# A change to a kernel

A Trainium2 kernel in raw Bass. Each change is traced through the code before it is run; then its result is given, and at the end why.

## The inputs

From the reference program:

~~~python
kernel_name = 'mk_xattn_ffn_d2_seqx_r4_63d3e3'
~~~

The reference program's inputs, by name, type and shape:

~~~text
x: float32 [4, 512, 256]
ctx_1024: float32 [4, 512, 256]
mask_Bx1xSxS2_ik0: int32 [4, 1, 512, 512]
L0_xattn_W_Q: float32 [256, 256]
L0_xattn_W_K: float32 [256, 256]
L0_xattn_W_V: float32 [256, 256]
L0_xattn_W_O: float32 [256, 256]
L0_ffn_ln1_g: float32 [256]
L0_ffn_ln1_b: float32 [256]
L0_ffn_ln2_g: float32 [256]
L0_ffn_ln2_b: float32 [256]
L0_ffn_wq: float32 [256, 256]
L0_ffn_bq: float32 [256]
L0_ffn_wk: float32 [256, 256]
L0_ffn_bk: float32 [256]
L0_ffn_wv: float32 [256, 256]
L0_ffn_bv: float32 [256]
L0_ffn_wo: float32 [256, 256]
L0_ffn_bo: float32 [256]
L0_ffn_gate_w: float32 [256, 8]
L0_ffn_gate_b: float32 [8]
L0_ffn_w1: float32 [8, 256, 1024]
L0_ffn_b1: float32 [8, 1024]
L0_ffn_w2: float32 [8, 1024, 256]
L0_ffn_b2: float32 [8, 256]
L1_xattn_Wq: float32 [256, 256]
L1_xattn_bq: float32 [256]
L1_xattn_Wk: float32 [256, 256]
L1_xattn_bk: float32 [256]
L1_xattn_Wv: float32 [256, 256]
L1_xattn_bv: float32 [256]
L1_xattn_Wo: float32 [256, 256]
L1_xattn_bo: float32 [256]
L1_ffn_Wg: float32 [256, 256]
L1_ffn_bg: float32 [256]
L1_ffn_We: float32 [8, 256, 256]
L1_ffn_be: float32 [8, 256]
~~~

## The kernel

This version passes the check below. Parts that the changes do not touch are left out, as marked.

~~~python
from contextlib import ExitStack
import numpy as np
import concourse.bass as bass
from concourse import mybir
F32 = mybir.dt.float32
BF16 = mybir.dt.bfloat16
I32 = mybir.dt.int32
U32 = mybir.dt.uint32
ALU = mybir.AluOpType
ACT = mybir.ActivationFunctionType
AX = mybir.AxisListType
P = 128
B, S, D, H = 4, 512, 256, 16
# ... lines 14 to 41 left out
class Memory:
    def __init__(self, nc, ctx):
        def sb(name, shape, dt=F32):
            return ctx.enter_context(nc.sbuf_tensor(name, shape, dt))
# ... lines 46 to 210 left out
        self.cut = sig("cut", CUTS)
# ... lines 212 to 287 left out
    if t == 0:
        dve.wait_ge(a.mask_loaded.sem, a.mask_loaded.at(b, 16))
    dve.tensor_scalar(a.mem.mbS[:, t, :], a.mem.mint[:, t, :], 0.0, MASKED, ALU.is_equal,
                      ALU.mult).then_inc(a.mbS_ready.sem, 1)
    dve.wait_ge(a.mbS_ready.sem, a.mbS_ready.at(b, t + 1))
def project_vector(dve, a):
    mem = a.mem
    ps = mem.ps
    last = a.norms - 1
    def statistics_first(b):
        if b:
            dve.wait_ge(a.aggr[0].sem, a.aggr[0].at(b - 1, T))
        for t in range(T):
            dve.bn_stats(mem.stats[:, t, :], mem.x[:, b, t, :]).then_inc(a.stat[0].sem, 1)
        for t in range(T):
            dve.wait_ge(a.stat[0].sem, a.stat[0].at(b, t + 1))
            dve.bn_aggr(mem.mv_in[:, b, t, :], mem.stats[:, t, :]).then_inc(a.aggr[0].sem, 1)
    def normalise_first(b):
        wait_alone(dve, a.scale[0].sem, a.scale[0].at(b, 2), a.passed["dve"])
        if type(b) is not int or b:
            dve.wait_ge(a.hT_ps.sem, a.hT_ps.at(b))
        for t in range(T):
            dve.tensor_scalar(mem.hn[:, t, :], mem.x[:, b, t, :], mem.mv_in[:, b, t, 0:1], mem.rstd_in[:, b, t:t + 1],
                              ALU.subtract, ALU.mult).then_inc(a.first_norm.sem, 1)
    def statistics(b):
        for t in range(T):
            if a.norms == 2:
                dve.wait_ge(a.first_norm.sem, a.first_norm.at(b, t + 1))
            src = mem.x[:, b, t, :] if a.norms == 1 else mem.hn[:, t, :]
            dve.bn_stats(mem.stats[:, t, :], src).then_inc(a.stat[last].sem, 1)
        for t in range(T):
            wait_alone(dve, a.stat[last].sem, a.stat[last].at(b, t + 1), a.passed["dve"])
            dve.bn_aggr(mem.mv[:, t, :], mem.stats[:, t, :]).then_inc(a.aggr[last].sem, 1)
    def normalise(b):
        wait_alone(dve, a.scale[last].sem, a.scale[last].at(b, 2), a.passed["dve"])
        if a.norms == 1 and (type(b) is not int or b):
            dve.wait_ge(a.hT_ps.sem, a.hT_ps.at(b))
        for t in range(T):
            src = mem.x[:, b, t, :] if a.norms == 1 else mem.hn[:, t, :]
            dve.tensor_scalar(mem.hn[:, t, :], src, mem.mv[:, t, 0:1], mem.rstd[:, t:t + 1],
                              ALU.subtract, ALU.mult).then_inc(a.hn_ready.sem, 1)
    def values(b, k):
        dve.wait_ge(a.v_ps.sem, a.v_ps.at(b, k + 1))
        for t in range(2):
            out = mem.v[:, b, :, 2 * k + t, :]
            got = ps[:, 6 + k, t * D:(t + 1) * D].rearrange("p (g d) -> p g d", g=NG)
            if a.rows is None:
                ins = dve.tensor_copy(out, got)
            else:
                row = mem.rows[:, a.rows, :].rearrange("p (g d) -> p g d", g=NG)
                ins = dve.tensor_tensor(out, got, row, ALU.add)
        ins.then_inc(a.v_ready.sem, 1)
    def rest(b, n):
        dve.wait_ge(a.hi.sem, a.hi.at(b, n + 1))
        dve.wait_ge(a.lo.sem, a.lo.at(b, n - 1))
        dve.scalar_tensor_tensor(mem.res[n % 2], ps[:, 2 + n, :], bias_of(a, n), mem.parts[n][:, 0, :],
                                 ALU.add, ALU.subtract).then_inc(a.r1.sem, 1)
    def body(b, ahead):
        if not a.cross:
            if ahead is not None:
                normalise_first(ahead)
                statistics(ahead)
            values(b, 0)
            if ahead is not None:
                normalise(ahead)
            values(b, 1)
        else:
            values(b, 0)
            values(b, 1)
        if ahead is None:
            if a.masked:
                for t in range(T):
                    mask_for_maxima(dve, a, 0, t)
            early_maxima(dve, a, 0)
        for n in range(QK):
            rest(b, n)
            if a.cross and ahead is not None:
                if n == 0:
                    statistics(ahead)
                if n == 1:
# ... lines 368 to 374 stand in the diff
        if a.norms == 2:
            for b in range(early):
                if b == early - 1:
                    dve.wait_ge(before.x_done.sem, before.x_done.at(early))
                statistics_first(b)
            dve.wait_ge(a.aggr[0].sem, a.aggr[0].at(early))
            normalise_first(0)
        statistics(0)
    def begin():
        normalise(0)
    def rest_of_batches():
        for sem, value in a.rest:
            dve.wait_ge(sem, value)
        if a.norms == 2:
            dve.wait_ge(a.aggr[1].sem, a.aggr[1].at(1))
            for b in range(early, B):
                statistics_first(b)
            dve.wait_ge(a.aggr[0].sem, a.aggr[0].at(B))
        each_batch(dve, body)
    return start, begin, rest_of_batches
def project_gpsimd(pool, a):
    mem = a.mem
    last = a.norms - 1
    def scale_first(b):
        pool.wait_ge(a.aggr[0].sem, a.aggr[0].at(b, T))
        pool.tensor_scalar(mem.var_in[:, b, :], mem.mv_in[:, b, :, 1], EPS, None, ALU.add).then_inc(a.scale[0].sem, 1)
        pool.wait_ge(a.scale[0].sem, a.scale[0].at(b, 1))
        pool.tensor_tensor(mem.rstd_in[:, b, :], mem.var_in[:, b, :], mem.neghalf[:, :], ALU.pow)\
            .then_inc(a.scale[0].sem, 1)
    def scale(b):
        wait_alone(pool, a.aggr[last].sem, a.aggr[last].at(b, T), a.passed["pool"])
        pool.tensor_scalar(mem.var[:, :], mem.mv[:, :, 1], EPS, None, ALU.add).then_inc(a.scale[last].sem, 1)
        pool.wait_ge(a.scale[last].sem, a.scale[last].at(b, 1))
        pool.tensor_tensor(mem.rstd[:, :], mem.var[:, :], mem.neghalf[:, :], ALU.pow).then_inc(a.scale[last].sem, 1)
    def third(b, n):
        pool.wait_ge(a.midp.sem, a.midp.at(b, n + 1))
        pool.tensor_tensor(mem.parts[n][:, 2, :], mem.res[n % 2], mem.parts[n][:, 1, :],
                           ALU.subtract).then_inc(a.lo.sem, 1)
    def body(b, ahead):
        for n in range(QK):
            if n == 0 and ahead is not None:
                scale(ahead)
            third(b, n)
    if a.norms == 2:
        for b in range(B - 1):
            scale_first(b)
    scale(0)
    if a.norms == 2:
        scale_first(B - 1)
    if a.fresh:
        ones_beside(pool, a)
    each_batch(pool, body)
def ones_beside(pool, a):
    mem = a.mem
    pool.wait_ge(a.scale[-1].sem, 2)
    for s in range(NG):
        pool.memset(mem.kst[s][ROWS:P, :, :], 1.0).then_inc(a.preset.sem, 1)
    pool.wait_ge(a.preset.sem, NG)
    for g in range(2):
        pool.memset(mem.vg[g][:, :, :, DK + 1:VW], 0.0).then_inc(a.preset.sem, 1)
        pool.memset(mem.vg[g][:, :, :, DK:DK + 1], 1.0).then_inc(a.preset.sem, 1)
def project_scalar(act, a):
    mem = a.mem
    ps = mem.ps
    def tokens(b, odd):
        hT = tokens_of(a, odd)
        for c in range(C):
            act.wait_ge(a.hT_ps.sem, a.hT_ps.at(b, c + 1))
            if c == 0 and (type(b) is not int or b):
                act.wait_ge(a.qk_ps.sem, a.qk_ps.at(b if a.cross else b - 1))
            if a.affine is None:
                ins = act.activation(hT[:, c, :], ps[:, c, :], ACT.Copy)
            else:
                g, s = a.affine + c, a.affine + C + c
                ins = act.activation(hT[:, c, :], ps[:, c, :], ACT.Identity, bias=mem.cols[:, s:s + 1],
                                     scale=mem.cols[:, g:g + 1])
            ins.then_inc(a.hT_ready.sem, 1)
    def context(b):
        for c in range(C):
            act.wait_ge(a.cT_ps.sem, a.cT_ps.at(b, c + 1))
# ... lines 455 to 480 left out
    def begin():
        act.sem_inc(a.hT_ready.sem, a.hT_ready.lead)
        if a.cross:
            act.sem_inc(a.cT_ready.sem, a.cT_ready.lead)
        if a.cross:
            context(0)
        else:
            tokens(0, 0)
# ... lines 489 to 522 left out
            ins.then_inc(a.v_ps.sem, 1)
        for n in range(QK):
            if ahead is None and n < UNITS // EACH:
                early_scores(pe, a, n)
            if n == C:
                if a.q_loaded is not None:
                    pe.wait_ge(*a.q_loaded)
                pe.wait_ge(a.hT_ready.sem, a.hT_ready.at(b, C))
            src = hT if of_query(n) else kv
            pe.wait_ge(a.lo.sem, a.lo.at(b - 1, n + 1))
            for c in range(C):
                ins = pe.matmul(ps[:, 2 + n, :], a.w[:, 0 if of_query(n) else 1, c, (n % C) * P:(n % C + 1) * P],
                                src[:, c, :], start=(c == 0), stop=(c == C - 1))
            ins.then_inc(a.qk_ps.sem, 1)
            if a.cross and ahead is not None:
                if n == 0:
                    turn_tokens(b)
                if n == QK - 2:
                    turn_context(ahead)
            if n == QK - 2 and not a.cross and ahead is not None:
                turn_tokens(ahead)
    def begin():
        if a.cross:
            pe.sem_inc(a.cT_ps.sem, a.cT_ps.lead)
        pe.sem_inc(a.qk_ps.sem, a.qk_ps.lead)
        pe.sem_inc(a.v_ready.sem, a.v_ready.lead)
        pe.sem_inc(a.lo.sem, a.lo.lead)
        if a.cross:
            turn_context(0)
        else:
            turn_tokens(0)
    return begin, lambda: each_pair(pe, body)
def project_sync(sp, a):
    mem = a.mem
    def context(b):
        if a.cross:
            sp.wait_ge(a.cT_ps.sem, a.cT_ps.at(b))
            sp.dma_start(mem.cin[:, :, :], a.dram["ctx"][b]).then_inc(a.c_loaded.sem, 16)
    def parts(b, n):
        half = slice((n % C) * P, (n % C + 1) * P)
        out = a.dram["q" if of_query(n) else "k"][b, half, :, :]
        sp.wait_ge(a.lo.sem, a.lo.at(b, n + 1))
        runs = ((0, 3), (3, 5), (5, 6))
        for i, (r0, r1) in enumerate(runs):
            if of_query(n):
                src = mem.parts[n][:, 0:r1 - r0, :]
            else:
                src = mem.parts[n][:, i:i + 1, :].to_broadcast([P, r1 - r0, S])
            sp.dma_start(out[:, r0:r1, :], src).then_inc(a.stored[n].sem, 16)
    def body(b, second):
        for n in range(QK):
            if n == QK - 1 and second is not None:
                context(second)
            parts(b, n)
    def begin():
        for n in range(QK):
            sp.sem_inc(a.stored[n].sem, a.stored[n].lead)
        context(0)
    def rest_of_batches():
        context(1)
        if a.masked:
            load_mask(sp, a, 0)
        with sp.Fori(0, B - 2) as b:
            body(b, b + 2)
        for n in range(QK):
            sp.wait_ge(a.stored[n].sem, a.stored[n].at(1))
        load_stacks(sp, a, 0, 0)
        load_stacks(sp, a, 0, 1)
        body(B - 2, None)
        body(B - 1, None)
    return begin, rest_of_batches
UNITS = T * HG
ROUND = NG * UNITS
LEAD = UNITS + 12
CUTS = 4
QUOTIENT, STEPS = 3, 2
DEEP = 3
ST, SB = 0, DEEP
OB = 2 * DEEP
MISC = OB + 1
# ... lines 603 to 609 stand in the diff
M_STEP, TURN_STEP = 8, 12
OUT_TURNS = (3, 5)
OUT_TILES = ((2, 3), (2, 4), (3, 3), (3, 4))
def before(b, n):
    n -= DEEP
    if n < 0:
        b = b - 1
        n = max(m for m in range(ROUND) if m % DEEP == (n + DEEP) % DEEP)
    return NG * b + n // UNITS, n % UNITS
def led(G, g, u):
    n = LEAD + u
    more = n // UNITS
    return (G + more, (g + more) % NG, n % UNITS) if type(G) is not int or G + more < B * NG else None
def led_bank(n):
    return SB + n % ROUND % DEEP
def attend_sync(sp, a, meanwhile, then=None):
    mem = a.mem
    def shift(b, g):
        G = NG * b + g
        sp.wait_ge(a.m_sb.sem, a.m_sb.at(G, 1))
        sp.dma_start(mem.qst[g][ROWS:KROWS, :, :], mem.mT[:, :]).then_inc(a.shift[g].sem, 16)
    def body(b, first, last):
        for g in range(NG):
            G = NG * b + g
            ahead = (b, g + 2) if g < 2 else (b + 1, g - 2)
            if not (last and g >= 2):
                if not (first and g < 2):
                    sp.wait_ge(a.st_ps.sem, a.st_ps.at(G - 1))
                load_stacks(sp, a, *ahead)
            if a.self_block and g == OUT_TILES[-1][0] and not first:
                store(b - 1)
            if not (last and g == NG - 1):
                shift(*((b, g + 1) if g < NG - 1 else (b + 1, 0)))
            if a.masked and g == 0 and not last:
                sp.wait_ge(a.mbS_ready.sem, a.mbS_ready.at(b, T))
                load_mask(sp, a, b + 1)
            if meanwhile is not None:
                meanwhile(sp, b, g)
    def store(b):
        for k in range(2):
            sp.wait_ge(a.acc_ready.sem, a.acc_ready.at(b, k + 1))
            sp.dma_start(a.dram["acc"][b, :, 2 * k:2 * k + 2, :], mem.total_x[:, 2 * k:2 * k + 2, :])\
              .then_inc(a.acc_stored.sem, 16)
    if a.self_block:
        sp.sem_inc(a.acc_stored.sem, a.acc_stored.lead)
    for n in range(2 * C):
        sp.wait_ge(a.stored[n].sem, a.stored[n].at(B))
    shift(0, 0)
    body(0, True, False)
    with sp.Fori(1, B - 1) as b:
        body(b, False, False)
    body(B - 1, False, True)
    if then is not None:
        then()
    if a.self_block:
        store(B - 1)
def last_sums(eng, a, name, b, k):
    if a.rows is None:
        return
    mem = a.mem
    two = slice(2 * k, 2 * k + 2)
    x = mem.x[:, b, two, :]
    eng.wait_ge(a.op_used.sem, a.op_used.at(b, k + 1))
    if not a.self_block:
        row = mem.rows[:, a.rows + 1:a.rows + 2, :].to_broadcast([P, 2, D])
        eng.tensor_tensor(x, x, row, ALU.add).then_inc(a.x_done.sem, 1)
        return
    u = mem.block_in[:, two, :]
    eng.wait_ge(a.acc_stored.sem, a.acc_stored.at(b))
    eng.tensor_tensor(mem.total_x[:, two, :], x, u, ALU.add).then_inc(a.acc_ready.sem, 1)
    wait_alone(eng, a.acc_ready.sem, a.acc_ready.at(b, k + 1), a.passed[name])
    eng.tensor_copy(x, u).then_inc(a.x_done.sem, 1)
def attend_gpsimd(pool, a):
    mem = a.mem
    def gather(b, g):
        G = NG * b + g
        if not (type(b) is int and G < 2):
            wait_alone(pool, a.pv.sem, a.pv.at(G - 1), a.passed["pool"])
        pool.tensor_copy(mem.vg[g % 2][:, :, :, 0:DK],
                         mem.v[:, b, g, :, :].rearrange("p t (h d) -> p t h d", h=HG)).then_inc(a.vg_ready.sem, 1)
# ... lines 690 to 699 left out
def attend_scalar(act, a, meanwhile):
# ... lines 701 to 728 left out
    def body(b, first, last):
        for g in range(NG):
            G = NG * b + g
            for u in range(UNITS):
                exps(b, g, u)
                if g == 1 and not first and u in OUT_TURNS:
                    oT_copy(b - 1, OUT_TURNS.index(u))
                if u == LATE and not (first and g == 0):
                    out_copy(G - 1)
                if u == M_STEP and not (last and g == NG - 1):
                    maxima(G + 1, (b, g))
                if last and (g, u) == HALF_TURN:
                    oT_copy(b, 0, LAST_TURN[0])
                if a.masked and not last and (g, u) in MASK_STEPS:
                    mask_copy(b + 1, MASK_STEPS.index((g, u)))
# ... lines 744 to 753 left out
    meanwhile()
    for c in range(1, C):
        oT_copy(B - 1, c, LAST_TURN[c])
def attend_tensor(pe, a, meanwhile):
# ... lines 758 to 839 left out
    def body(b, first, last):
# ... lines 841 to 843 left out
        for g in range(NG):
            G = NG * b + g
            for u in range(UNITS):
# ... lines 847 to 859 left out
                if g == 1 and not first and u in OUT_TURNS:
                    turn_out(b - 1, OUT_TURNS.index(u))
                if u == M_STEP and not (last and g == NG - 1):
# ... lines 863 to 865 left out
                if (g, u) in OUT_TILES and not first:
                    project_out(b - 1, OUT_TILES.index((g, u)))
                if last and (g, u) == HALF_TURN:
                    turn_out(b, 0, LAST_TURN[0])
                if a.masked and not last and (g, u) in MASK_STEPS:
                    i = MASK_STEPS.index((g, u))
# ... lines 872 to 887 left out
            misc[0] = None
        scores(1, v, UNITS - LEAD + v, (1, v - DEEP) if v >= DEEP else None)
        if v == DEEP:
            maxima(0)
    body(0, True, False)
    with pe.Fori(1, B - 1) as b:
        body(b, False, False)
    body(B - 1, False, True)
    G = B * NG - 1
    products(G, NG - 1, T - 1)
    turn(G)
    meanwhile()
    for c in range(1, C):
        turn_out(B - 1, c, LAST_TURN[c])
    for t in range(T):
        project_out(B - 1, t, LAST_OUT[t // 2])
    pe.wait_ge(a.op_used.sem, a.op_used.at(B))
def attend_vector(dve, a, meanwhile, beside=None):
    mem = a.mem
    ps = mem.ps
    def split(G):
        dve.wait_ge(a.s_max.sem, a.s_max.at(G, HG * T))
        if not (type(G) is int and G < 1):
            dve.wait_ge(a.m_ps.sem, a.m_ps.at(G))
        m = mem.m[:, :, :]
        hi, mid, lo = (mem.mparts[:, :, i, :] for i in range(PARTS))
        dve.tensor_scalar(hi, m, -1.0, None, ALU.mult).then_inc(a.cut.sem, 1)
        dve.wait_ge(a.cut.sem, a.cut.at(G, 1))
        dve.scalar_tensor_tensor(mem.mres[:, :, :], m, -1.0, hi, ALU.mult, ALU.subtract).then_inc(a.cut.sem, 1)
        dve.wait_ge(a.cut.sem, a.cut.at(G, 2))
        dve.tensor_copy(mid, mem.mres[:, :, :]).then_inc(a.cut.sem, 1)
        dve.wait_ge(a.cut.sem, a.cut.at(G, 3))
        dve.tensor_tensor(lo, mem.mres[:, :, :], mid, ALU.subtract).then_inc(a.cut.sem, 1)
    def normalise(G, b, g, first):
        dve.wait_ge(a.ot_ps.sem, a.ot_ps.at(G, 1))
        if g == 0 and not first:
            dve.wait_ge(a.oT_ps.sem, a.oT_ps.at(b - 1, C))
        got = ps[:, MISC, :].rearrange("p (t h d) -> p t h d", t=T, h=HG)
        dve.tensor_scalar(mem.den[:, :, :], got[:, :, :, DK], 1e-30, None, ALU.max).then_inc(a.quotient.sem, 1)
        dve.wait_ge(a.quotient.sem, a.quotient.at(G, 1))
        dve.reciprocal(mem.rden[:, :, :], mem.den[:, :, :]).then_inc(a.quotient.sem, 1)
        dve.wait_ge(a.quotient.sem, a.quotient.at(G, 2))
        out = mem.o[:, :, g * GW:(g + 1) * GW].rearrange("p t (h d) -> p t h d", h=HG)
        dve.tensor_tensor(out, got[:, :, :, 0:DK], mem.rden[:, :, :].unsqueeze(3).to_broadcast([P, T, HG, DK]),
                          ALU.mult).then_inc(a.quotient.sem, 1)
    def residual(b, k, bank=MISC):
        two = slice(2 * k, 2 * k + 2)
        x = mem.x[:, b, two, :]
        got = ps[:, bank, :].rearrange("p (t d) -> p t d", t=2)
        row = None if a.rows is None else mem.rows[:, a.rows + 1:a.rows + 2, :].to_broadcast([P, 2, D])
        if not a.self_block:
            dve.wait_ge(a.op_ps.sem, a.op_ps.at(b, k + 1))
            ins = dve.tensor_tensor(x, got, x, ALU.add)
            ins.then_inc(a.op_used.sem, 1)
            return
        u = mem.block_in[:, two, :]
        if type(b) is not int or b:
            wait_alone(dve, a.x_done.sem, a.x_done.at(b - 1, k + 1), a.passed["dve"])
        for t in range(2 * k, 2 * k + 2):
            ins = dve.tensor_scalar(mem.block_in[:, t, :], mem.x[:, b, t, :], mem.mv_in[:, b, t, 0:1],
                                    mem.rstd_in[:, b, t:t + 1], ALU.subtract, ALU.mult)
        ins.then_inc(a.step.sem, 1)
        dve.wait_ge(a.step.sem, a.step.at(b, STEPS * k + 1))
        dve.tensor_tensor(u, u, row, ALU.add).then_inc(a.step.sem, 1)
        dve.wait_ge(a.step.sem, a.step.at(b, STEPS * k + 2))
        dve.wait_ge(a.op_ps.sem, a.op_ps.at(b, k + 1))
        dve.tensor_tensor(u, got, u, ALU.add).then_inc(a.op_used.sem, 1)
    def body(b, first, last):
        for g in range(NG):
            G = NG * b + g
            for u in range(UNITS):
                unit = led(G, g, u)
                if unit is not None:
                    led_group, s, v = unit
                    if a.masked and s == 0 and v < T:
                        mask_for_maxima(dve, a, b + 1, v)
                    maximum(dve, a, led_group, v, led_bank(UNITS * g + u))
                    if v == UNITS - 1:
                        split(led_group)
                if u == TURN_STEP + 1 and not (first and g == 0):
                    normalise(G - 1, b if g else b - 1, (g - 1) % NG, first)
                if not first and (g, u - 1) in OUT_TILES[1::2]:
                    residual(b - 1, OUT_TILES[1::2].index((g, u - 1)))
                if last and (g, u) == NEXT_STAGE:
                    meanwhile()
    split(0)
    for v in range(LEAD - UNITS):
        maximum(dve, a, 1, v, led_bank(UNITS - LEAD + v))
    body(0, True, False)
    with dve.Fori(1, B - 1) as b:
        body(b, False, False)
    body(B - 1, False, True)
    normalise(B * NG - 1, B - 1, NG - 1, False)
    if beside is not None:
        dve.wait_ge(a.oT_ps.sem, a.oT_ps.at(B))
        beside()
    for k in range(2):
        residual(B - 1, k, LAST_OUT[k])
        last_sums(dve, a, "dve", B - 1, k)
    dve.wait_ge(a.x_done.sem, a.x_done.at(B))
CHOICE = 2 * T + 2
DEPTH = 6
ABSENT = 2 * NT * P
class Mixture:
    def __init__(self, nc, stage, mem, dram, name, affine, gate_width, row, hidden, b2, weights, loads,
                 x_done, space, acc_stored, gathered, earlier, scattered=None, fetched=None):
        self.mem, self.dram, self.name, self.affine = mem, dram, name, affine
        self.width, self.row, self.hidden, self.b2 = gate_width, row, hidden, b2
        self.weights, self.loads = weights, loads
        self.space, self.x_done, self.acc_stored = space, x_done, acc_stored
        self.used = []
        def sig(what, per, lead=0):
            self.used.append(stage.enter_context(nc.semaphore(f"{name}_{what}")))
            return Signal(self.used[-1], per, lead)
        self.passed = {eng: stage.enter_context(nc.semaphore(f"{name}_{eng}_passed")) for eng in ("dve",)}
        self.stat = sig("stat", T)
        self.aggr = sig("aggr", T)
        self.scale = sig("scale", 2)
        self.rn_ready = sig("rn_ready", 1)
        self.rn_stored = sig("rn_stored", 16)
        self.rnT_ps = sig("rnT_ps", C, C)
        self.rnT_ready = sig("rnT_ready", C, C)
        self.g_ps = sig("g_ps", 2)
        self.logit = sig("logit", 2, 2)
        self.choice = sig("choice", CHOICE)
        if hidden is None:
            self.ntop = sig("ntop", 1)
            self.exps = sig("exps", T, T)
        self.route = sig("route", 1)
        self.operands = sig("operands", 1)
        self.products = sig("products", 1)
        self.experts = sig("experts", 1)
        self.routed = sig("routed", 1)
        leads = [16 * earlier * len(range(j, SLOTS, DEPTH)) for j in range(DEPTH)]
        self.gathered = [Signal(gathered[j], 16, leads[j]) for j in range(DEPTH)]
        self.stored = [Signal(scattered[j], 16) for j in range(DEPTH)] if hidden is not None else \
            [sig(f"stored{j}", 16) for j in range(DEPTH)]
        self.tx_ps = sig("tx_ps", 1)
        self.xT_ready = sig("xT_ready", 1, 2)
        self.h_ps = sig("h_ps", 2)
        self.mid_ready = sig("mid_ready", 2, 2)
        self.tm_ps = sig("tm_ps", 2, 2)
        self.midT_ready = sig("midT_ready", 2, 2)
        self.y_ps = sig("y_ps", 1, 2)
        self.y_sum = sig("y_sum", 1, 2)
        if hidden is None:
            self.y_ready = sig("y_ready", 1)
        if hidden is not None:
            self.acc_loaded = sig("acc_loaded", 16)
        self.fetched = [Signal(sem, 16 * T) for sem in fetched] if fetched else [sig(f"fetched{b}", 16) for b in range(B)]
        self.x_ready = sig("x_ready", 1)
        if hidden is None:
            self.out_stored = sig("out_stored", 16)
def gate_vector(dve, m):
    mem = m.mem
    ps = mem.ps
    def statistics(b):
        if b:
            dve.wait_ge(m.aggr.sem, m.aggr.at(b - 1, T))
        for t in range(T):
            dve.bn_stats(mem.stats[:, t, :], mem.x[:, b, t, :]).then_inc(m.stat.sem, 1)
        for t in range(T):
            dve.wait_ge(m.stat.sem, m.stat.at(b, t + 1))
            dve.bn_aggr(mem.mv_g[:, b, t, :], mem.stats[:, t, :]).then_inc(m.aggr.sem, 1)
    def normalise(b):
        dve.wait_ge(m.scale.sem, m.scale.at(b, 2))
        for t in range(T):
            ins = dve.tensor_scalar(mem.rn[:, b, t, :], mem.x[:, b, t, :], mem.mv_g[:, b, t, 0:1],
                                    mem.rstd_g[:, b, t:t + 1], ALU.subtract, ALU.mult)
        ins.then_inc(m.rn_ready.sem, 1)
    def body(b):
        if m.hidden is None:
            dve.wait_ge(m.exps.sem, m.exps.at(b))
        for k in range(2):
            dve.wait_ge(m.g_ps.sem, m.g_ps.at(b, k + 1))
            got = ps[:, 2 + k, 0:2 * m.width].rearrange("p (t d) -> p t d", t=2)
            row = mem.rows[:, m.row:m.row + 1, 0:m.width].to_broadcast([P, 2, m.width])
            dve.tensor_tensor(mem.logits[:, 2 * k:2 * k + 2, 0:m.width], got, row, ALU.add).then_inc(m.logit.sem, 1)
        for t in range(T):
            wait_alone(dve, m.logit.sem, m.logit.at(b, t // 2 + 1), m.passed["dve"])
            dve.max(mem.top8[:, t, :], mem.logits[:, t, 0:m.width]).then_inc(m.choice.sem, 1)
        if m.hidden is None:
            dve.wait_ge(m.choice.sem, m.choice.at(b, T))
            dve.tensor_scalar(mem.ntop[:, :], mem.top8[:, :, 0], -1.0, None, ALU.mult).then_inc(m.ntop.sem, 1)
        for t in range(T):
            wait_alone(dve, m.choice.sem, m.choice.at(b, t + 1), m.passed["dve"])
            dve.max_index(mem.idx8[:, t, :], mem.top8[:, t, :], mem.logits[:, t, 0:m.width]).then_inc(m.choice.sem, 1)
        dve.wait_ge(m.choice.sem, m.choice.at(b, 2 * T))
# ... lines 1076 to 1082 stand in the diff
            if b == early - 1:
                dve.wait_ge(before.x_done.sem, before.x_done.at(early))
            statistics(b)
    def begin():
        normalise(0)
    def between():
        for b in range(1, early):
            normalise(b)
    def rest_of_batches():
        for b in range(early, B):
            statistics(b)
        body(0)
        for b in range(early, B):
            normalise(b)
        with dve.Fori(1, B) as b:
            body(b)
    return start, begin, between, rest_of_batches
def gate_gpsimd(pool, m):
    mem = m.mem
    for b in range(B):
        pool.wait_ge(m.aggr.sem, m.aggr.at(b, T))
        pool.tensor_scalar(mem.var_g[:, b, :], mem.mv_g[:, b, :, 1], EPS, None, ALU.add).then_inc(m.scale.sem, 1)
        pool.wait_ge(m.scale.sem, m.scale.at(b, 1))
        pool.tensor_tensor(mem.rstd_g[:, b, :], mem.var_g[:, b, :], mem.neghalf[:, :], ALU.pow).then_inc(m.scale.sem, 1)
def gate_scalar(act, m):
    mem = m.mem
    ps = mem.ps
    def turned(b):
        for c in range(C):
            act.wait_ge(m.rnT_ps.sem, m.rnT_ps.at(b, c + 1))
            if b == 1 and c == 0:
                act.wait_ge(m.x_done.sem, m.x_done.at(B))
            if b >= 2:
                act.wait_ge(m.g_ps.sem, m.g_ps.at(b - 1))
            if m.affine is None:
                ins = act.activation(mem.rnT[b % 2][:, c, :], ps[:, c, :], ACT.Copy)
            else:
                g, s = m.affine + c, m.affine + C + c
                ins = act.activation(mem.rnT[b % 2][:, c, :], ps[:, c, :], ACT.Identity, bias=mem.cols[:, s:s + 1],
                                     scale=mem.cols[:, g:g + 1])
            ins.then_inc(m.rnT_ready.sem, 1)
    def body(b):
        if b + 1 < B:
            turned(b + 1)
        if m.hidden is None:
            act.wait_ge(m.ntop.sem, m.ntop.at(b, 1))
            for t in range(T):
                act.activation(mem.exps[:, t, :], mem.logits[:, t, :], ACT.Exp, bias=mem.ntop[:, t:t + 1],
                               accum_out=mem.sum[:, b, t:t + 1]).then_inc(m.exps.sem, 1)
    def begin():
        act.sem_inc(m.rnT_ready.sem, m.rnT_ready.lead)
        if m.hidden is None:
            act.sem_inc(m.exps.sem, m.exps.lead)
        turned(0)
    def rest_of_batches():
        for b in range(B):
            body(b)
    return begin, rest_of_batches
def gate_tensor(pe, m):
    mem = m.mem
    ps = mem.ps
    def turn(b):
        pe.wait_ge(m.rnT_ready.sem, m.rnT_ready.at(b))
        pe.wait_ge(m.rn_ready.sem, m.rn_ready.at(b, 1))
        for c in range(C):
            for t in range(T):
                ins = pe.transpose(ps[:, c, t * P:(t + 1) * P], mem.rn[:, b, t, c * P:(c + 1) * P], mem.ident[:, :])
            ins.then_inc(m.rnT_ps.sem, 1)
    def body(b):
        if b + 1 < B:
            turn(b + 1)
        pe.wait_ge(m.rnT_ready.sem, m.rnT_ready.at(b, C))
        pe.wait_ge(m.logit.sem, m.logit.at(b))
        for k in range(2):
            for t in range(2):
                for c in range(C):
                    ins = pe.matmul(ps[:, 2 + k, t * m.width:(t + 1) * m.width],
                                    mem.rnT[b % 2][:, c, (2 * k + t) * P:(2 * k + t + 1) * P], mem.gate[:, c, 0:m.width],
                                    start=(c == 0), stop=(c == C - 1))
            ins.then_inc(m.g_ps.sem, 1)
    def begin():
        pe.sem_inc(m.rnT_ps.sem, m.rnT_ps.lead)
        turn(0)
# ... lines 1166 to 1433 left out
def combine_sync(sp, m, out, loaded, next_loads, meanwhile=None):
# ... lines 1435 to 1447 left out
    if meanwhile is not None:
        sp.wait_ge(m.h_ps.sem, m.h_ps.at(SLOTS))
        meanwhile()
# ... lines 1451 to 1465 left out
def combine_vector(dve, m, between=()):
# ... lines 1467 to 1469 left out
    for b in range(B):
# ... lines 1471 to 1478 left out
        if b < len(between):
            if b == 0:
                dve.wait_ge(m.x_ready.sem, 1)
            between[b]()
WA, WB, WC = 0, 1, 0
def program(nc, x, ctx_in, mask, wa, wb, wc, cols, rows, b1c, b2, gate0, w1, w2, gate1, we, be, out):
# ... lines 1485 to 1494 left out
    with ExitStack() as ctx:
# ... lines 1496 to 1537 left out
                         w1.rearrange("p c e f -> p (c e) f")[:, G, :]).then_inc(weights[0], 16)
        def all_weights(sp, b, g):
            G = NG * b + g
            sp.dma_start(mem.we.rearrange("p c e d -> p (c e) d")[:, G, :],
                         we.rearrange("p c e d -> p (c e) d")[:, G, :]).then_inc(weights[1], 16)
            if type(b) is int and b == 0:
                some = slice(g * E // NG, (g + 1) * E // NG)
                sp.dma_start(mem.be[:, some, :], be[:, some, :]).then_inc(weights[1], 16)
        pieces = [(mem.b2, b2)] + [(mem.w2[:, f, :, :], w2[:, f, :, :]) for f in range(FT)]
        layer0, layer1 = (loaded, 16 * len(first)), (loaded, 16 * (len(first) + len(second)))
        with ExitStack() as again:
            xa0 = Attention(nc, again, mem, dram, "xa0", WA, True, 1, None, {"qk": 0}, None, True, False, True,
                            ((x_rest, 16 * (B - 1)), (weights_a, 32)), (x_first, 16), (weights_qo, 32))
            sa0 = Attention(nc, again, mem, dram, "sa0", WB, False, 2, 12, {"qk": 4}, 0, False, True, False,
                            (layer0,), acc_stored=acc_stored)
            me0 = Mixture(nc, ctx, mem, dram, "me0", 16, E, 4, F, mem.b2,
                          (weights[0], 16 * (C * E + len(pieces))), pieces,
                          sa0.x_done, (sa0.pv.sem, sa0.pv.at(B * NG)), sa0.acc_stored, gathered, 0, scattered=scattered)
        xa1 = Attention(nc, ctx, mem, dram, "xa1", WC, True, 1, None, {"qk": 8}, 2, False, False, True,
                        (layer1, (me0.x_ready.sem, me0.x_ready.at(B))))
        me1 = Mixture(nc, ctx, mem, dram, "me1", None, D, 4, None, mem.be, (weights[1], 16 * (C * E + NG)), (),
                      xa1.x_done, None, None, gathered, 1, fetched=fetched)
        with nc.Block() as block:
            @block.sync
            def _(sp):
                sp.dma_start(*tokens[0]).then_inc(x_first, 16)
                begin, rest = project_sync(sp, xa0)
                begin()
                load_first(sp)
                load_tokens(sp)
                rest()
                attend_sync(sp, xa0, other_loads)
                begin, rest = project_sync(sp, sa0)
                begin()
                rest()
                attend_sync(sp, sa0, first_weights, lambda: last_weights(sp, me0))
                begin, rest = project_sync(sp, xa1)
                combine_sync(sp, me0, None, loaded, second, begin)
                rest()
                attend_sync(sp, xa1, all_weights)
                combine_sync(sp, me1, out, loaded, ())
            @block.gpsimd
            def _(pool):
                constants(pool)
                project_gpsimd(pool, xa0)
                attend_gpsimd(pool, xa0)
                project_gpsimd(pool, sa0)
                attend_gpsimd(pool, sa0)
                gate_gpsimd(pool, me0)
                expert_gpsimd(pool, me0, (xa0, sa0))
                project_gpsimd(pool, xa1)
                attend_gpsimd(pool, xa1)
                gate_gpsimd(pool, me1)
                expert_gpsimd(pool, me1)
            @block.scalar
            def _(act):
                begin, rest = project_scalar(act, xa0)
                begin()
                act.wait_ge(weights_a, 32)
                rest()
                begin, rest = project_scalar(act, sa0)
                attend_scalar(act, xa0, begin)
                rest()
                begin, rest = gate_scalar(act, me0)
                attend_scalar(act, sa0, begin)
                rest()
                expert_scalar(act, me0)
                begin, rest = project_scalar(act, xa1)
                begin()
                rest()
                begin, rest = gate_scalar(act, me1)
                attend_scalar(act, xa1, begin)
                rest()
                expert_scalar(act, me1)
            @block.vector
            def _(dve):
                def last_values(a):
                    dve.wait_ge(a.vg_ready.sem, a.vg_ready.at(B * NG))
                start, begin, rest = project_vector(dve, xa0)
                start()
                begin()
                rest()
                start, begin, rest = project_vector(dve, sa0)
                attend_vector(dve, xa0, lambda: (start(xa0), begin()))
                rest()
                start, begin, between, rest = gate_vector(dve, me0)
                attend_vector(dve, sa0, lambda: (start(sa0), last_values(sa0), begin()), between)
                rest()
                route_vector(dve, me0)
                expert_vector(dve, me0)
                start, begin, rest = project_vector(dve, xa1)
                combine_vector(dve, me0, (start, begin))
                rest()
                start, begin, between, rest = gate_vector(dve, me1)
                attend_vector(dve, xa1, lambda: (start(xa1), last_values(xa1), begin()), between)
                rest()
                route_vector(dve, me1)
                expert_vector(dve, me1)
                combine_vector(dve, me1)
            @block.tensor
            def _(pe):
                pe.wait_ge(setup, 13)
                begin, rest = project_tensor(pe, xa0)
                begin()
                pe.wait_ge(weights_a, 32)
                rest()
                begin, rest = project_tensor(pe, sa0)
                attend_tensor(pe, xa0, begin)
                pe.wait_ge(*layer0)
                rest()
                begin, rest = gate_tensor(pe, me0)
                attend_tensor(pe, sa0, begin)
                rest()
                route_tensor(pe, me0)
                expert_tensor(pe, me0)
                begin, rest = project_tensor(pe, xa1)
                begin()
                pe.wait_ge(*layer1)
                rest()
                begin, rest = gate_tensor(pe, me1)
                attend_tensor(pe, xa1, begin)
                rest()
                route_tensor(pe, me1)
                expert_tensor(pe, me1)
def kernel(**inputs):
    import concourse.bacc as bacc
    from concourse.bass_utils import run_bass_kernel_spmd
    a = {k: np.asarray(v) for k, v in inputs.items()}
    def weight(w):
        return w.reshape(C, P, -1).transpose(1, 0, 2)
    def weights(names, turned):
        return np.ascontiguousarray(np.stack([weight(a[n].T if turned else a[n]) for n in names], 1))
    def col(v):
        return v.reshape(C, P).T
    def row(v):
        return np.broadcast_to(np.pad(v, (0, D - v.size)), (P, D))
    zero = np.zeros(D, np.float32)
    f0, x1, f1 = "L0_ffn_", "L1_xattn_", "L1_ffn_"
    arrays = {
        "x": a["x"], "ctx": a["ctx_1024"], "mask": a["mask_Bx1xSxS2_ik0"],
        "wa": weights(["L0_xattn_W_Q", "L0_xattn_W_K", "L0_xattn_W_V", "L0_xattn_W_O"], True),
        "wb": weights([f0 + "wq", f0 + "wk", f0 + "wv", f0 + "wo"], False),
        "wc": weights([x1 + "Wq", x1 + "Wk", x1 + "Wv", x1 + "Wo"], True),
        "cols": np.concatenate([col(v) for v in (
            zero, zero, a[f0 + "bq"], a[f0 + "bk"], a[x1 + "bq"], a[x1 + "bk"],
            a[f0 + "ln1_g"], a[f0 + "ln1_b"], a[f0 + "ln2_g"], a[f0 + "ln2_b"])], 1),
        "rows": np.stack([
            np.stack([row(v) for v in (a[f0 + "bv"], a[f0 + "bo"], zero, zero, a[f0 + "gate_b"])], 1),
            np.stack([row(v) for v in (zero, zero, a[x1 + "bv"], a[x1 + "bo"], a[f1 + "bg"])], 1)]),
        "b1c": a[f0 + "b1"].reshape(E * FT, P).T,
        "b2": np.broadcast_to(a[f0 + "b2"], (P, E, D)),
        "gate0": weight(a[f0 + "gate_w"]),
        "w1": a[f0 + "w1"].reshape(E, C, P, F).transpose(2, 1, 0, 3),
        "w2": a[f0 + "w2"].reshape(E, FT, P, D).transpose(2, 1, 0, 3),
        "gate1": weight(a[f1 + "Wg"]),
        "we": a[f1 + "We"].reshape(E, C, P, D).transpose(2, 1, 0, 3),
        "be": np.broadcast_to(a[f1 + "be"], (P, E, D)),
    }
    arrays = {f"in_{k}": np.ascontiguousarray(v) for k, v in arrays.items()}
    nc = bacc.Bacc("TRN2", target_bir_lowering=False, num_devices=1)
    ins = [nc.dram_tensor(k, v.shape, mybir.dt.from_np(v.dtype), kind="ExternalInput").ap() for k, v in arrays.items()]
    out = nc.dram_tensor("out", (B, S, D), F32, kind="ExternalOutput").ap()
    program(nc, *ins, out)
    r = run_bass_kernel_spmd(nc, [arrays], core_ids=[0])
    return r.results[0]["out"]
~~~

## The check

Each version is built for the chip and then run in the instruction-level simulator with its race detector on. The run must end, and the outputs must be finite and agree with the reference within bounds. A version can fail by a data race, a semaphore race, a deadlock, NaN or inf, wrong values, a read of memory that it has not written, or a refusal by the build. The simulator fills memory that was never written with NaN and refuses most reads of bytes that still belong to an earlier tile.

## Change 1, to the kernel above

~~~diff
--- before.py
+++ after.py
@@ -368,7 +368,7 @@
                     normalise(ahead)
             if ahead is None and n + 1 < UNITS // EACH:
                 early_maxima(dve, a, n + 1)
-    early = B - 1
+    early = B - 2
     def start(before=None):
         if a.x_first is not None:
             dve.wait_ge(*a.x_first)
@@ -603,7 +603,7 @@
 MASK_STEPS = ((2, 9), (3, 9))
 KEY_TILES = 2
 MASK_ROUNDS = T // KEY_TILES
-NEXT_STAGE = (3, 5)
+NEXT_STAGE = (2, 6)
 HALF_TURN = (3, 13)
 LAST_TURN, LAST_OUT = (5, 2), (3, 4)
 LATE = 2
@@ -1076,7 +1076,7 @@
         dve.tensor_scalar(mem.expert_u[:, :], mem.idx8[:, :, 0], E - 1, None, ALU.bitwise_and).then_inc(m.choice.sem, 1)
         wait_alone(dve, m.choice.sem, m.choice.at(b, CHOICE - 1), m.passed["dve"])
         dve.tensor_copy(mem.expert[:, b, :], mem.expert_u[:, :]).then_inc(m.choice.sem, 1)
-    early = B - 1
+    early = B - 2
     def start(before):
         dve.sem_inc(m.logit.sem, m.logit.lead)
         for b in range(early):
~~~

### Trace

1. Hunks.
 - `early = B - 1` becomes `B - 2` in `project_vector`: with B = 4, from 3 to 2. It moves `statistics_first(2)`, touching `mem.stats`, `mem.mv_in`, `stat[0]`, `aggr[0]`, and changes the `before.x_done` wait value.
 - `NEXT_STAGE` goes from (3, 5) to (2, 6): the place in the last `attend_vector` body where `meanwhile()` runs.
 - `early` in `gate_vector` likewise goes from 3 to 2: batch 2's gate statistics and `normalise(2)` move to `rest_of_batches`, touching `mem.stats`, `mem.mv_g`, `mem.rn`, `aggr`, `rn_ready`.

2. Hunk 1, which stage it reaches. The code in `start` and `rest_of_batches` that uses `early` stands under `if a.norms == 2`. The constructor calls give 1 for xa0 and xa1 and 2 for sa0, in the slot that fits `norms`; so sa0 is the stage to trace.

3. Vector queue for sa0, by hand. `attend_vector(dve, xa0, lambda: (start(xa0), begin()))` runs `start`, then `begin`, inside the last xa0 body; `rest()` comes after it.
 - `start`: `statistics_first(0)`; for b = 1, a wait on `before.x_done.at(2)`, then `statistics_first(1)`; a wait on `aggr[0].at(2)`; `normalise_first(0)`; `statistics(0)`.
 - `begin`: `normalise(0)`, whose first line is `wait_alone(dve, a.scale[last].sem, a.scale[last].at(b, 2), ...)` with last = 1 and b = 0.
 - Only in `rest`: `for b in range(early, B): statistics_first(b)`, now b = 2 and 3.

 Each `statistics_first` adds T = 4 to `aggr[0]`, so before `rest` it has received 8 increments, where formerly it received 12.

4. Is data order sound for the moved batch? `statistics_first(2)` reads `mem.x[:, 2]` after `attend_vector` has closed with `dve.wait_ge(a.x_done.sem, a.x_done.at(B))`, so x is final. `mem.stats` reuse is held by `aggr[1].at(1)` in `rest` and by `aggr[0].at(b - 1, T)` inside the function. No race here.

5. Who raises `scale[1]` for batch 0? `project_gpsimd`, in program order:
 - `for b in range(B - 1): scale_first(b)` gives b = 0, 1, 2. The diff does not touch this loop.
 - Then `scale(0)`, then `scale_first(B - 1)`.

 `scale_first(2)` begins with `pool.wait_ge(a.aggr[0].sem, a.aggr[0].at(b, T))`, which asks for batch 2's fourth increment, the twelfth of the stage. The Pool queue cannot issue `scale(0)` behind that unmet wait.

6. Does the cycle close?
 - Pool at `scale_first(2)` needs the 12th `aggr[0]` increment, issued by Vector in `rest`.
 - Vector reaches `rest` only after `begin`, where `normalise(0)` needs two increments of `scale[1]`.
 - Those two come from `scale(0)`, behind the Pool's wait.

 Could `scale[0]` increments stand in for `scale[1]`? The code indexes them as separate signals, each counted per batch from its own start, and `scale_first` increments only `a.scale[0].sem`. Could another Vector caller issue batch 2's statistics? `statistics_first` is called only in the two places listed. `normalise_first(0)` itself is met, since `scale_first(0)` needs only four. So Vector stops in `normalise(0)` and Pool in `scale_first(2)`, on every schedule. Before the change, 12 increments preceded `begin`, so the Pool loop ran through.

7. Hunk 2. At b = 3, g = 2, u = 6, `residual(2, 0)` has been issued at u = 5; `residual(2, 1)` comes at (3, 5), after `meanwhile()`. For sa0's Vector start the wait is now on x batches 0 and 1, whose residuals ran in body(1) and body(2), so that wait does not depend on the later residual. The LEAD of 28 means `led` returns None from u = 4 of group 14, so no maxima are held behind `meanwhile()`.

8. A second question: in sa0's attention, `last_values(sa0)` now waits for all 16 gathers at (2, 6), while Pool's `last_sums` for batch 2, k = 1 waits on `op_used.at(2, 2)`, raised at (3, 5). Whether `gather(3, 3)` stands before that sum is in left-out lines 690 to 699, so this stays open. For xa0 `last_sums` returns at `if a.rows is None`, if its None arguments are the rows.

9. Hunk 3. `gate_gpsimd` has only per-batch scaling in order 0 to 3, with nothing behind batch 2 that `normalise(0)` or `normalise(1)` needs. In `rest`, statistics of 2 and 3 precede `body(0)`; `normalise(2)` follows it. The Tensor queue's `body(0)` turns batch 1, which `between` covers, before producing `g_ps` for batch 0. That closes without a cycle.

10. Weighing. The certain fault is the cycle of step 6: Vector on `scale[1]`, Pool on `aggr[0]` of batch 2, in the projection of sa0, before its attention or the gate runs. The possible fault of step 8 lies later. No race or wrong value is met earlier in the printed lines. The forecast is a deadlock.

Verdict before the run: it deadlocks (chance of passing: 2 in 100).

### Result

The version deadlocked.

~~~text
DeadlockException: Deadlock detected!
simulate(): machine quiescent with 31 timeline(s) still parked — deadlock:
  core 0 I-1151: parked on SemWait { wait: SyncWait { sync_type: semaphore, id: 180, ant_name: Some("sa0_aggr0"), wait_mode: sem_ge_imm, wait_value: Some(12), wait_reg: None }, receive_overhead_ns: 35 }
  core 0 I-12852: parked on SemWait { wait: SyncWait { sync_type: semaphore, id: 171, ant_name: Some("xa0_quotient"), wait_mode: sem_ge_imm, wait_value: Some(42), wait_reg: None }, receive_overhead_ns: 29 }
  core 0 I-19437: parked on SemWait { wait: SyncWait { sync_type: semaphore, id: 192, ant_name: Some("sa0_lo"), wait_mode: sem_ge_reg, wait_value: None, wait_reg: Some("SP_tmp_308") }, receive_overhead_ns: 0 }
[cut]
~~~

## Trying a fix

Step 6 found it: `sa0_aggr0` at 12 is the Pool's wait in `scale_first(2)`, ahead of `scale(0)`. Pool must scale two batches first. Step 8 understates: the gate's `normalise(0)` at (2, 6) needs Pool scales likely queued behind `op_used.at(2, 2)`, raised at (3, 5).

~~~diff
--- before.py
+++ after.py
@@ -417,9 +417,10 @@
             third(b, n)
     if a.norms == 2:
-        for b in range(B - 1):
+        for b in range(B - 2):
             scale_first(b)
     scale(0)
     if a.norms == 2:
-        scale_first(B - 1)
+        for b in range(B - 2, B):
+            scale_first(b)
     if a.fresh:
         ones_beside(pool, a)
@@ -969,5 +970,5 @@
                 if not first and (g, u - 1) in OUT_TILES[1::2]:
                     residual(b - 1, OUT_TILES[1::2].index((g, u - 1)))
-                if last and (g, u) == NEXT_STAGE:
+                if last and (g, u) == (NEXT_STAGE if a.rows is None else (3, 5)):
                     meanwhile()
     split(0)
~~~

`scale(0)` now needs only the eight `aggr[0]` increments issued before `begin`. With `rows` set, the gate starts after `residual(2, 1)`, so Pool can finish its sums; xa0, which has no such sums, keeps (2, 6). Semaphore totals stay the same. The risk is memory shared in left-out lines: sa0's earlier writes of `hn` or `stats` might meet a reader in xa0. Passing is likelier than not. Chance of passing: 77 in 100.

The patched version passed the check.

The run confirms that the patched version ends without the deadlock; it was not run on a chip. The reordered Pool loop cures that fault, and both `early = B - 2` stay. `(3, 5)` where `rows` is set gives up the earlier gate start; it rests on left-out lines, and no run tested it alone. "needs only the eight": `scale(0)` also awaits `aggr[1]`. "Pool must": two batches are the most that may stand ahead of `scale(0)`; one would also end this cycle. `early = B - 1` in `project_vector` would not do with xa0's start at (2, 6): `statistics_first(2)` would then stand ahead of xa0's `residual(2, 1)`, which still has to write part of batch 2's x at (3, 5).

## Why change 1 failed

The rule comes from the code: on its queue, a wait must not stand ahead of work on which the awaited increment depends. Formerly `start` issued three batches' statistics, as many as Pool scaled before `scale(0)`.

The place of `meanwhile()` falls under the same rule. `gate_gpsimd` follows `attend_gpsimd` on Pool, so the gate's `normalise(0)` waits for all of Pool's attention work. If that includes batch 2's last sums, as step 8 takes it, Vector must issue `residual(2, 1)` first. The old (3, 5) did so, because the residual stands before the `meanwhile()` test in the same unit. This second cycle is likely rather than shown: no run reached it.

A chip would hang on the first cycle too: the Trainium skill's PSUM page calls the Vector and GpSimd queues strict FIFO, and its page on debugging hangs names unsatisfiable semaphore waits as a cause.

The trace in hindsight. Steps 5 and 6 decided it, and the counts 8 and 12 in step 3 recount correctly. Step 2 read `norms` from argument position because the constructor is left out; the message's `sa0_aggr0` supports it. Step 8 asked about `gather(3, 3)` and left the nearer question unasked: Pool reaches `gate_gpsimd` only after `attend_gpsimd`, so the gate's `normalise(0)` waits for the batch 2 sums, if Pool makes them in its attention, wherever that gather stands. Step 9 looked at the order inside `gate_gpsimd` and not at what stands ahead of it on Pool. The patched version passed with the gate's two early batches kept, which bears out step 9 on hunk 3 with the start at (3, 5). It does not settle step 8 for (2, 6), where only xa0 still starts its next stage.

To carry over. When a change moves one batch's producer work from an early phase to a later one, check the other engine's loop over the same batches: if its wait for the moved batch precedes work that the early phase itself awaits, the two queues lock. When a change moves a whole phase earlier, check also what the other engine must finish before it can serve that phase.
